# A change to a kernel

A Trainium2 kernel in raw Bass. Each change is traced through the code before it is run; then its result is given, and at the end why.

## The kernel

This version passes the check below. Parts that the changes do not touch are left out, as marked.

~~~python
import concourse.bass as bass
from concourse import mybir
from contextlib import ExitStack
import math
import struct
F32 = mybir.dt.float32
F16 = mybir.dt.float16
BF16 = mybir.dt.bfloat16
I32 = mybir.dt.int32
ALU = mybir.AluOpType
ACT = mybir.ActivationFunctionType
AX = mybir.AxisListType
def wait(engine, semaphore, value):
    if not isinstance(value, int) or value > 0:
        engine.wait_ge(semaphore, value)
def flamingo_kernel(nc, x, ctx_in, mask, g_xattn, g_ffn,
                    wv0, wk0, wq0, wo0, bo0, gate_w, sh_gate, sh_up, sh_down, rt_gate, rt_up, rt_down,
                    wq1, bq1, wkv1, bkv1, wo1, bo1, w_gate, w_up, w_down, out):
    B, S, E = x.shape
# ... lines 20 to 23 left out
    KC = 12
    KP = S2 // KC
    ROWS = H * S
    NTOK = B * S
    TT = NTOK // 128
    HALF = NTOK // 2
    G = 4
    HG = H // G
    GC = HG * S
    T0 = 8
    R0 = 2 * S
    HALF_ROWS = ROWS // 2
# ... lines 36 to 39 left out
    T1 = ROWS // 128
# ... lines 41 to 54 left out
    EARLY = (B - 2) * S // 128
    ctx = ExitStack()
    with ctx:
# ... lines 58 to 60 left out
        def sem(name):
            if name not in sems:
                sems[name] = ctx.enter_context(nc.semaphore(name))
            return sems[name]
        ident = sb("ident", [128, 128])
        ident16 = sb("ident16", [128, 128], F16)
# ... lines 67 to 114 left out
        c_in = [sb(f"c_in{p}", [KP, KC, E]) for p in range(2)]
# ... lines 116 to 124 left out
        at = [0]
        def carve(shape, dt=F32):
            size = 1
            for n in shape[1:]:
                size *= n
            words = size if dt in (F32, I32) else (size + 1) // 2
            t = region[0:shape[0], at[0]:at[0] + words]
            at[0] += words
            assert at[0] <= REGION, at[0]
            if dt is not F32:
                t = t.bitcast(dt)
            if len(shape) > 2:
                dims = [f"d{n}" for n in range(len(shape) - 1)]
                t = t.rearrange(f"p ({' '.join(dims)}) -> p {' '.join(dims)}", **dict(zip(dims, shape[1:])))
            return t
        q0_flat = carve([97, B * ROWS + 128 - R0], F16)
        q0 = q0_flat[:, 0:B * ROWS].rearrange("q (b r) -> q b r", b=B)
        c_stack = [carve([97, G, KC, 128], F16) for _ in range(2)]
        hole_at = at[0]
        u0 = carve([128, 2, 2, R0])
        out0_w = carve([128, 4, 128])
        c_sum = [carve([KP, 8, 32]) for _ in range(2)]
        any_row = [carve([KP, S]) for _ in range(2)]
        u_raw = [carve([128, R0]) for _ in range(2)]
        inv_b = carve([128, R0])
        sum_3 = carve([KP, 3, E])
        sum_1 = carve([KP, E])
# ... lines 152 to 158 stand in the diff
        mask_bias = [m[:, 0:S2].rearrange("q (c k) -> q c k", c=KC) for m in mask_flat]
        before_p0 = at[0]
        p0 = carve([KP, KC, HALF_ROWS])
        after_p0 = at[0]
        c_pv = [carve([KP, KC, 8, 32]) for _ in range(2)]
        sum_6 = carve([KP, 6, E])
        spread_w = carve([128, 4, 32])
        at[0] = before_p0
# ... lines 167 to 173 left out
        at[0] = 0
# ... lines 175 to 179 left out
        queries_dead = at[0]
        d_w = carve([128, NE + 1, IC, 128])
        g_split = carve([128, NE + 1, 2, INNER0], F16)
        u_split = carve([128, NE + 1, 2, INNER0], F16)
        scores_dead = at[0]
        d_split = carve([128, NE + 1, 2, IC, 128], F16)
        at[0] = 0
        q1 = carve([128, 2, B, ROWS], F16)
# ... lines 188 to 198 stand in the diff
        u1 = carve([128, 2, ROWS])
        at[0] = before_p1
        a1_w = carve([128, H, 128])
        xs_split = carve([128, 2, NTOK], F16)
        xn_split = carve([128, 2, NTOK], F16)
        x_exp = [carve([128, 2, 512], F16) for _ in range(2)]
        hot_mask = [carve([128, 512], F16) for _ in range(2)]
        silu0 = carve([128, 2, 512])
        act0 = carve([128, 2, 512])
        act_split = [carve([128, 2, 512], F16) for _ in range(3)]
# ... lines 209 to 212 left out
        halves1 = [t.bitcast(F16).rearrange("p (n c k) -> p n c k", n=2, c=KC)
                   for t in (u_flat[:, tern_words:tern_words + KC * 128], wg_sb[:].rearrange("p n j h -> p (n j h)"))]
        w_tern, w_tern_t = (t.bitcast(BF16).rearrange("p (n j h) -> p n j h", n=3, j=JC)
                            for t in (g_flat[:, words:words + words // 2], u_flat[:, 0:words // 2]))
        at[0] = 0
        xq = carve([128, TT, E], BF16)
        xq_t = carve([128, TT, 128], BF16)
        hq = carve([128, 2, INNER1], BF16)
        hq_t = carve([128, 2, JC, 128], BF16)
# ... lines 222 to 227 stand in the diff
        T_BANK = 6
        def score_banks1(par, t):
            first = 3 * ((t + par) % 2)
            return bank[:, first:first + 3, 0:4 * KP]
        def pair(u):
            return bank[:, 3 + 2 * (u % 2):5 + 2 * (u % 2), :]
        def pair_flat(u, dt=F32):
            t = pair(u).rearrange("p a b -> p (a b)")
            return t if dt is F32 else t.bitcast(dt)
        def pair_chunks(u, cols):
# ... lines 238 to 244 left out
        def wait_ring0(pe, b, par, *what):
            k, at_b, at_par = RING0.index(what) - 2, b, par
            while True:
# ... lines 248 to 256 left out
                kind, n = RING0[k][:2]
# ... lines 258 to 263 left out
                elif kind == "prep":
                    pe.wait_ge(sem(f"ct_done0_{n}"), at_b + 2)
# ... lines 266 to 274 left out
        def wait_apart(engine, name, *waits):
            for semaphore, count in waits:
                wait(engine, semaphore, count)
            engine.sem_inc(sem(f"passed_{name}"), 1)
# ... lines 279 to 286 left out
        def per_use(b, par, n):
            if isinstance(b, int):
                return ((b - par) // 2 + 1) * n
            return (b - par) * (n // 2) + n
# ... lines 291 to 301 left out
        assert EARLY == TT - 1
        def in_bank_7(t):
            return bank[:, 7, 128 * (t % 4):128 * (t % 4 + 1)]
        def load(engine, name, pairs):
# ... lines 306 to 335 stand in the diff
            grp = 0 if t < GROUPS1[1][0] else 1
            first = GROUPS1[grp][0]
            if t == first:
                wait_apart(sp, "sp", (sem("pv_done1"), 4 * (b - 1) + 2 * grp + 2))
            wait_apart(sp, "sp", (sem("low_done1"), b * T1 + t + 1))
            sp.dma_start_transpose(p1[grp][:, 1, :, 128 * (t - first):128 * (t - first + 1)],
                                   halves1[(t + par) % 2][:, 1].rearrange("p c k -> p (c k)"))\
                .then_inc(turned1(b, par, t)[0], 16)
        def sync_inverse_out1(sp, b, par, grp):
            a, z = GROUPS1[grp]
            wait_apart(sp, "sp", (sem("inverse_row1"), 2 * b + grp + 1))
            sp.dma_start(inverse_rows[par, 128 * a:128 * z].rearrange("(t p) -> t p", p=128), inverse_row[0:z - a, :])\
                .then_inc(sem("inverse_out1"), 16)
        def sync_inverse_back1(sp, b, par, grp):
            a, z = GROUPS1[grp]
            wait_apart(sp, "sp", (sem("inverse_out1"), (2 * b + grp + 1) * 16))
            wait_apart(sp, "sp", (sem("u_scaled1"), 2 * b + grp))
            sp.dma_start(x_norm_t[:, 128 * a:128 * z],
# ... lines 354 to 362 stand in the diff
            load(sp, "in_x", [(x_tok[:], x.rearrange("b s e -> (b s) e").rearrange("(t p) e -> p t e", p=128))])
# ... lines 364 to 372 stand in the diff
                    load(sp, "in_w1", [(wo1_sb[:], wo1.rearrange("e (k p) -> e k p", p=128)),
                                       (wq1_sb[:], wq1.rearrange("(k p) e -> p k e", p=128))])
                    kv = wkv1.rearrange("(k two part d) e -> two part d k e", two=2, part=2, d=D1)
                    for two in range(2):
# ... lines 377 to 414 stand in the diff
            sync_inverse_out1(sp, B - 1, 1, 1)
            sync_inverse_back1(sp, B - 1, 1, 1)
# ... lines 417 to 427 left out
        def pool_high1(pool, b, par, t):
# ... lines 429 to 438 stand in the diff
                pool.memset(m[:], 0.0).then_inc(sem("const_0"), 1)
# ... lines 440 to 443 left out
            for m in (ident, ident16, ident_b):
# ... lines 445 to 462 left out
            pool.memset(c_split0[:], 0.0).then_inc(sem("pad0"), 1)
            for e in range(NE):
                pool.memset(expert_id[:, e:e + 1], float(e - NE)).then_inc(sem("const"), 1)
            for p in range(2):
# ... lines 467 to 475 stand in the diff
            def mask0(b, par):
                wait_apart(pool, "pool", (sem("mask_in"), (b + 1) * 32), (sem("max_done0"), (b - 1) * T0),
                           (sem("st0"), (b - 1) * (2 * NP)))
                pool.tensor_scalar(mask_bias[par][:], mask_in[:].rearrange("q (p c) -> q c p", c=KC),
                                   0.0, NEG, ALU.is_equal, ALU.mult).then_inc(sem("mask_done"), 1)
            def context_pv0(b, par):
                wait_apart(pool, "pool", (sem(f"ctx_in0_{par}"), per_use(b, par, 16)), (sem("pv_done0"), 2 * (b - 1)),
                           (sem("pv_const"), 4))
                pool.tensor_copy(c_pv[par][:, :, :, 1:17], c_in[par][:].rearrange("p c (j d) -> p c j d", d=16))\
                    .then_inc(sem("c_pv0"), 1)
            def context_sum0(b, par):
                pool.tensor_tensor(sum_6[:], c_in[par][:, 0:6, :], c_in[par][:, 6:12, :], ALU.add).then_inc(sem("sum_step0"), 1)
# ... lines 488 to 492 left out
                pool.tensor_tensor(c_sum[par][:, :, 1:17], sum_1[:].rearrange("p (j d) -> p j d", d=16),
                                   sum_3[:, 2, :].rearrange("p (j d) -> p j d", d=16), ALU.add).then_inc(sem("c_sum0"), 1)
# ... lines 495 to 524 left out
            def low_weights(third):
                part = slice(3 * third, 3 * third + 3)
                for n, (w, split) in enumerate(((g_w, g_split), (u_w, u_split))):
                    pool.wait_ge(sem("gu_high"), 2 * third + n + 1)
                    pool.tensor_tensor(split[:, part, 1, :], w[:, part, :], split[:, part, 0, :], ALU.subtract)\
                        .then_inc(sem("gu_low"), 1)
# ... lines 531 to 537 stand in the diff
                pool.wait_ge(sem("hot_mask"), r + 1)
# ... lines 539 to 549 left out
            pool_rstd(pool, 3, 2 * TT + 4, (4, TT))
# ... lines 551 to 558 stand in the diff
        def pe_norm_t(pe, layer):
            pe.wait_ge(sem("ln_norm"), TT * (layer + 1))
            wait(pe, sem("const"), 1)
# ... lines 562 to 568 left out
        def pe_norm_half(pe, tiles):
            pe.wait_ge(sem("ln_norm"), TT * 2 + tiles[-1] + 1)
            for t in tiles:
# ... lines 572 to 578 stand in the diff
                                 c_stack[par][0:96, t // 2, 4 * k:4 * k + 4, 0:KP], start=True, stop=True)
            last.then_inc(sem("scores0"), 1)
        def pe_neg0(pe, b, par, h, place):
            pe.wait_ge(sem("negc0"), b * 2 + (h + 1))
            for t in range(4):
                last = pe.matmul(place[:, 0, R0 * t:R0 * (t + 1)], negc[:, t:t + 1].broadcast_to((R0, 128)), ident16[0:R0, 0:R0],
                                 start=True, stop=True)
            if h == 0:
                last = pe.matmul(place[:, 1, 0:S], none_valid[:].broadcast_to((R0, 128)), ident16[0:R0, 0:S],
                                 start=True, stop=True)
            last.then_inc(sem("neg_turned0"), 1)
        def pe_st0(pe, b, par, h, i):
# ... lines 591 to 594 left out
            for n in range(2):
# ... lines 596 to 599 left out
                for g in range(2):
                    rows = HALF_ROWS * h + GC * g
# ... lines 602 to 604 left out
        def pe_pv0(pe, b, par, h, i):
            if i == 0:
                wait(pe, sem("u_raw0"), b * 2 + h)
                pe.wait_ge(sem("c_sum0"), b + 1)
# ... lines 609 to 630 left out
        def pe_prep0(pe, b, n, place):
            pe.wait_ge(sem("low0"), b + 1)
            if isinstance(b, int) and b == 0 and n == 0:
                pe.wait_ge(sem("const"), 3)
# ... lines 635 to 648 stand in the diff
            return bank[:, T_BANK, :].bitcast(F16)[:, 0:UC * 128]
        def pe_turn1(pe, b, par, t, u, after_proj=False):
            if u == 0:
                pe.wait_ge(sem("high_done1"), b * T1 + t + 1)
            wait(pe, sem("high_copied1"), 2 * (b * T1 + t) + u)
            if after_proj:
                pe.wait_ge(sem("block_done1"), b)
            if isinstance(b, int) and b == B - 1 and t in (3, 4) and u == 0:
                pe.wait_ge(sem("residual"), 2 * TT + (4 if t == 3 else EARLY))
            for c in range(UC):
                last = pe.transpose(turned_half1()[:, 128 * c:128 * (c + 1)], halves1[(t + par) % 2][:, 0, UC * u + c, :],
                                    ident16[:])
# ... lines 661 to 668 left out
            return bank[0:4, T_BANK, 384:512]
# ... lines 670 to 690 stand in the diff
            a, z = GROUPS1[grp]
            cols = 128 * (z - a)
            if first == 0:
                for t in (z - 2, z - 1):
                    pe.wait_ge(*turned1(b, par, t))
                pe.wait_ge(sem("high_copied1"), 2 * (b * T1 + z))
                wait(pe, sem("u_scaled1"), 2 * b + grp)
                if grp == 0:
# ... lines 699 to 705 stand in the diff
        @block.tensor
        def _(pe):
            pe_norm_t(pe, 0)
            pe.wait_ge(sem("diag"), 3)
            pe.matmul(bank[:, 2, 0:E], block_diag[:, 0, :], block_diag[:, 1, :], start=True, stop=True)\
                .then_inc(sem("w0_made"), 1)
            pe.wait_ge(sem("in_w0"), 32)
            pe.transpose(bank[:, 3, 0:E], wo0_sb[:], ident[:]).then_inc(sem("w0_made"), 1)
            pe.wait_ge(sem("ln_t"), 2)
            pe.wait_ge(sem("w0_place"), G)
            for n in range(2 * H):
# ... lines 717 to 722 left out
                if n == 8:
                    pe.wait_ge(sem("w0_place"), G + 4)
# ... lines 725 to 784 left out
            def heads4(two, k, n, lhs, rhs, name):
                rows = slice(64 * two, 64 * two + 64)
# ... lines 787 to 795 left out
            pe.wait_ge(sem("residual"), TT)
# ... lines 797 to 802 left out
            for t in range(TT):
                last = pe.matmul(bank[:, 2, NE * t:NE * (t + 1)], x_norm_t[:, 128 * t:128 * (t + 1)],
# ... lines 805 to 817 stand in the diff
            def hot_rows(n):
                half, e = n // (NE + 1), n % (NE + 1)
                if e < NE:
                    a, z = FFN_HALVES[half]
                    r = half * NE + e
                    wait(pe, sem("hot_mask"), r)
# ... lines 824 to 844 left out
                last = pe.matmul(bank[:, 7, 2 * k:2 * k + 2], wk1_sb[:, k, :], bq1_pad[:, k, :], start=True, stop=True)
# ... lines 846 to 852 stand in the diff
                half, e = n // (NE + 1), n % (NE + 1)
# ... lines 854 to 863 left out
                wait(pe, sem("act0"), m - 1)
# ... lines 865 to 905 left out
            def layer1(b, par, first, last):
                for t in range(T1):
# ... lines 908 to 912 left out
                    has_turn = not (first and t == 0)
                    proj = t == T1 - 1 and par == 0 and not first
                    if t >= 5:
                        product = (b, par, 0, 3 * (t - 5), 3 * (t - 4))
                    elif t < 2:
                        product = (b - 1, 1 - par, 0, 3 * (t + 2), 3 * (t + 3))
# ... lines 919 to 934 stand in the diff
                    elif has_turn:
                        pe_turn1(pe, *turn, 0)
                    if has_product:
                        pe_pv1(pe, *product[:4], middle)
                    if has_turn:
                        pe_turn1(pe, *turn, 0 if proj else 1, proj)
                    if has_product and middle < product[4]:
                        pe_pv1(pe, *product[:3], middle, product[4])
                    if proj:
                        pe_turn1(pe, *turn, 1)
                    if last and t in (3, 4):
                        pe.wait_ge(sem("high_copied1"), 2 * (b * T1 + t))
# ... lines 947 to 953 left out
            def up1(t):
                wait(pe, sem("act1"), t - 1)
# ... lines 956 to 959 left out
            def down1(t):
# ... lines 961 to 969 left out
                wait(pe, sem("final"), t - 1)
                if t == 1:
                    pe.wait_ge(sem("residual"), 3 * TT)
# ... lines 973 to 992 left out
        def act_norm_t(act, layer):
            for n in range(2):
                act.wait_ge(sem("ln_turned"), TT * layer + (4 if n == 0 else TT))
                cols = 512 if n == 0 else NTOK - 512
                act.copy(x_norm_t[:, 512 * n:512 * n + cols], bank[:, n, 0:cols]).then_inc(sem("ln_t"), 1)
# ... lines 998 to 1001 left out
        def act_u0(act, b, par, h):
# ... lines 1003 to 1006 left out
            act.copy(u_raw[h][:], bank[:, U_BANK, 0:R0]).then_inc(sem("u_raw0"), 1)
# ... lines 1008 to 1015 left out
        def act_exp1(act, b, par, t):
            act.wait_ge(sem("max_done1"), b * T1 + t + 1)
            wait(act, sem("low_done1"), b * T1 + t - 1)
            wait(act, sem("inv_done1"), (b - 1) * T1 + t + 1)
            act.activation(e_row[(t + par) % 2][:].rearrange("p (a k) -> p a k", a=3), score_banks1(par, t), ACT.Exp,
                           bias=neg_shift[:, t:t + 1], accum_out=row_sum[:, t:t + 1]).then_inc(sem("exp_done1"), 1)
        def act_high1(act, b, par, t, u):
            grp = 0 if t < GROUPS1[1][0] else 1
            at = t - GROUPS1[grp][0]
            act.wait_ge(sem("turned_high1"), 2 * (b * T1 + t) + u + 1)
            if at == 0:
                wait(act, sem("pv_done1"), 4 * (b - 1) + 2 * grp + u + 1)
            act.copy(p1[grp][:, 0, UC * u:UC * (u + 1), 128 * at:128 * (at + 1)],
                     turned_half1().rearrange("p (c r) -> p c r", c=UC)).then_inc(sem("high_copied1"), 1)
        def act_inverse1(act, b, grp):
            act.wait_ge(sem("inverse_turned1"), 2 * b + grp + 1)
# ... lines 1032 to 1049 stand in the diff
        def _(act):
            def load_table(function):
# ... lines 1052 to 1072 left out
            act.copy(wo0_t[:], bank[:, 3, 0:E]).then_inc(sem("w0_sb"), 1)
            for n in range(2 * H):
# ... lines 1075 to 1078 left out
                if n == 10:
                    act.wait_ge(sem("w0_made"), 3)
                    act.copy(out0_w[:].rearrange("p a e -> p (a e)"), bank[:, 4, :]).then_inc(sem("w0_sb"), 1)
# ... lines 1082 to 1094 left out
            def gu_high(third):
                part = slice(3 * third, 3 * third + 3)
                for w, split in ((g_w, g_split), (u_w, u_split)):
                    act.copy(split[:, part, 0, :], w[:, part, :]).then_inc(sem("gu_high"), 1)
# ... lines 1099 to 1107 left out
            for n in range(2):
                act.copy(wo1_t[:, 4 * n:4 * n + 4, :].rearrange("p a b -> p (a b)"), bank[:, 3 + n, :]).then_inc(sem("w1_t"), 1)
            def heads_out(dst, two, k, n, name, scale):
                act.activation(dst[:].rearrange("p (k two) e -> p two k e", two=2)[:, two, 4 * k:4 * k + 4, :],
                               bank[:, n, :].rearrange("p (k e) -> p k e", k=4), ACT.Copy, scale=scale).then_inc(sem(name), 1)
# ... lines 1113 to 1119 stand in the diff
                heads_out(out1_w, two, k, n, "heads_sb", 1.0)
            act.wait_ge(sem("top"), 1)
# ... lines 1122 to 1131 left out
            for n in range(2):
                cols = 512 if n == 0 else NTOK - 512
# ... lines 1134 to 1136 left out
            for a, z in FFN_HALVES:
                act.copy(xs_split[:, 0, a:z], bank[:, 5 if a == 0 else 6, 0:z - a]).then_inc(sem("xs_t"), 1)
            def hot_mask_out(n):
                half, e = n // (NE + 1), n % (NE + 1)
                if e < NE:
# ... lines 1142 to 1144 left out
                    wait(act, sem("x_exp"), r - 1)
                    act.copy(hot_mask[r % 2][:, 0:z - a], bank[:, 0, 0:z - a]).then_inc(sem("hot_mask"), 1)
            def act_high(m):
                a, z = FFN_HALVES[m // (UNITS0 // 2)]
                act.wait_ge(sem("act0"), m + 1)
                wait(act, sem("down0"), m - 2)
                act.copy(act_split[m % 3][:, 0, 0:z - a], act0[:, m % 2, 0:z - a]).then_inc(sem("act_high"), 1)
# ... lines 1152 to 1167 left out
            act.copy(xn_split[:, 0, :], x_norm_t[:]).then_inc(sem("xn_t"), 1)
            for m in range(UNITS0):
                a, z = FFN_HALVES[m // (UNITS0 // 2)]
                act.wait_ge(sem("up0"), 2 * m + 1)
                wait(act, sem("act0"), m - 1)
# ... lines 1173 to 1180 left out
                if m in (19, 21):
                    for n in ((0, 1), (2,))[(m - 19) // 2]:
                        act.wait_ge(sem("w_turned"), n + 1)
                        act.copy(w_tern_t[:, n].rearrange("p a b -> p (a b)"), tern_turned(n)).then_inc(sem("w_t"), 1)
# ... lines 1185 to 1195 left out
                if n == 1:
                    block_out(1)
# ... lines 1198 to 1209 stand in the diff
                    if proj:
                        act_block1(act, b)
# ... lines 1212 to 1228 left out
            act.copy(xq_t[:, 0:EARLY].rearrange("p a b -> p (a b)"), bank[:, 4, 0:64 * EARLY].bitcast(BF16)).then_inc(sem("xq_t"), 1)
            def turned_h(t):
                act.wait_ge(sem("hq_turned"), t + 1)
                wait(act, sem("down1"), t - 1)
                if t == LATE_AT:
                    act.copy(xq_t[:, TT - 1, :], bank[:, 4 + t % 2, 256:320].bitcast(BF16)).then_inc(sem("xq_t"), 1)
                act.copy(hq_t[:, t % 2].rearrange("p a b -> p (a b)"), bank[:, 4 + t % 2, 0:256].bitcast(BF16))\
                    .then_inc(sem("hq_t"), 1)
            for t in range(TT):
                act.wait_ge(sem("up1"), 2 * t + 1)
                wait(act, sem("act1"), t - 1)
# ... lines 1240 to 1248 left out
        def dve_stats(dve, layer, tiles):
            for t in tiles:
                if layer == 0:
                    dve.wait_ge(sem("in_x"), 16)
                else:
                    dve.wait_ge(sem("residual"), TT * (layer - 1) + t + 1)
                dve.bn_stats(stats[:, t, :], x_tok[:, t, :]).then_inc(sem("ln_stats"), 1)
            for t in tiles:
                dve.wait_ge(sem("ln_stats"), TT * layer + t + 1)
                dve.bn_aggr(mean_var[:, t, :], stats[:, t, :]).then_inc(sem("ln_var"), 1)
        def dve_norm(dve, number, tiles):
            dve.wait_ge(sem("ln_rstd"), number + 1)
            for t in tiles:
                dve.tensor_scalar(x_norm[:, t, :], x_tok[:, t, :], mean_var[:, t, 0:1], rstd[:, t:t + 1],
                                  ALU.subtract, ALU.mult).then_inc(sem("ln_norm"), 1)
        def dve_residual(dve, turned, gate, tiles, where):
            dve.wait_ge(sem("block_turned"), turned)
            for t in tiles:
                dve.scalar_tensor_tensor(x_tok[:, t, :], where(t), tanh_g[:, gate:gate + 1], x_tok[:, t, :],
                                         ALU.mult, ALU.add).then_inc(sem("residual"), 1)
# ... lines 1269 to 1277 left out
        def dve_neg0(dve, b, par, h, place):
# ... lines 1279 to 1286 left out
            if h == 0:
                wait(dve, sem("pv_done0"), (b - 1) * 2)
                dve.tensor_copy(any_row[par][:], place[0:KP, 1, 0:S]).then_inc(sem("any_row0"), 1)
        def dve_inv0(dve, b, h, place):
            dve.wait_ge(sem("spread0"), b * 2 + (h + 1))
# ... lines 1292 to 1302 stand in the diff
            dve.tensor_reduce(neg_max[:, t:t + 1], score_banks1(par, t), AX.XY, ALU.max, negate=True)\
                .then_inc(sem("raw_max1"), 1)
            dve.wait_ge(sem("raw_max1"), b * T1 + t + 1)
            wait(dve, sem("exp_done1"), (b - 1) * T1 + t + 1)
# ... lines 1307 to 1310 left out
        def dve_scale1(dve, b, par, grp):
            a, z = GROUPS1[grp]
            dve.wait_ge(sem("pv_done1"), b * 4 + 2 * grp + 2)
            dve.wait_ge(sem("inverse1"), (b * 2 + grp + 1) * 16)
            if grp == 0 and par == 0:
                wait(dve, sem("projected1"), b)
            dve.tensor_tensor(u1[:, par, 128 * a:128 * z], bank[:, U_BANK, 0:128 * (z - a)], x_norm_t[:, 128 * a:128 * z],
                              ALU.mult).then_inc(sem("u_scaled1"), 1)
        def dve_low1(dve, b, par, t):
# ... lines 1320 to 1324 left out
            dve.tensor_tensor(half[:, 1, :, 0:KP], e_row[(t + par) % 2][:].rearrange("p (c k) -> p c k", c=KC),
                              half[:, 0, :, 0:KP], ALU.subtract).then_inc(sem("low_done1"), 1)
        @block.vector
        def _(dve):
# ... lines 1329 to 1360 left out
            for p in range(2):
                dve.memset(c_pv[p][:, :, :, 0:1], 1.0).then_inc(sem("pv_const"), 1)
                dve.memset(c_sum[p][:, :, 0:1], float(KC)).then_inc(sem("pv_const"), 1)
            for n in range(2 * H):
                h, half = n // 2, n % 2
                dve.wait_ge(sem("q0_high"), n + 1)
                low = q0[64:96, 8 * half:8 * half + 8, S * h:S * (h + 1)]
# ... lines 1368 to 1374 stand in the diff
            dve_neg0(dve, 0, 0, 0, pair(0))
            dve_max0(dve, 0, 0, 4)
            def layer0(b, par, first, last):
                for h in range(2):
# ... lines 1379 to 1382 left out
                    if not first:
# ... lines 1384 to 1416 left out
            dve.wait_ge(sem("route"), 6)
# ... lines 1418 to 1425 stand in the diff
                    .then_inc(sem("xs_t"), 1)
            for third in range(3):
                part = slice(3 * third, 3 * third + 3)
                dve.wait_ge(sem("d_high"), third + 1)
                dve.scalar_tensor_tensor(d_split[:, part, 1].rearrange("p e c h -> p e (c h)"),
                                         d_w[:, part].rearrange("p e c h -> p e (c h)"), W_SCALE,
                                         d_split[:, part, 0].rearrange("p e c h -> p e (c h)"), ALU.mult, ALU.subtract)\
# ... lines 1433 to 1437 left out
            def act_low(m):
                a, z = FFN_HALVES[m // (UNITS0 // 2)]
                dve.wait_ge(sem("act_high"), m + 1)
                dve.tensor_tensor(act_split[m % 3][:, 1, 0:z - a], act0[:, m % 2, 0:z - a], act_split[m % 3][:, 0, 0:z - a],
                                  ALU.subtract).then_inc(sem("act_low"), 1)
# ... lines 1443 to 1468 left out
            for m in range(UNITS0):
# ... lines 1470 to 1476 left out
                wait(dve, sem("act_low"), m - 1)
# ... lines 1478 to 1487 left out
            for n in range(2 * H):
# ... lines 1489 to 1491 left out
                dve.scalar_tensor_tensor(q1[:, 1][part], bank[:, n % 4, 0:HALF].rearrange("p (b s) -> p b s", s=S),
                                         q_bias[:, h:h + 1], q1[:, 0][part], ALU.add, ALU.subtract).then_inc(sem("q1_low"), 1)
# ... lines 1494 to 1498 left out
            for half in halves1:
                for n in range(2):
                    dve.memset(half[:, n, :, KP:128], 0.0).then_inc(sem("const_set"), 1)
# ... lines 1502 to 1522 left out
            def quantise(call, a, z):
# ... lines 1524 to 1537 left out
                dve.tensor_tensor(x, x, scale.unsqueeze(2).broadcast_to((128, z - a, E)), ALU.mult).then_inc(sem("xq_s"), 1)
# ... lines 1539 to 1551 left out
            for t in range(TT):
# ... lines 1553 to 1576 left out
                wait(dve, sem("hq_turned"), t - 1)
# ... lines 1578 to 1599 left out
~~~

## The check

Each version is built for the chip and then run in the instruction-level simulator with its race detector on. The run must end, and the outputs must be finite and agree with the reference within bounds. A version can fail by a data race, a semaphore race, a deadlock, NaN or inf, wrong values, a read of memory that it has not written, or a refusal by the build. The simulator fills memory that was never written with NaN and refuses most reads of bytes that still belong to an earlier tile.

## Change 1, to the kernel above

~~~diff
--- before.py
+++ after.py
@@ -152,7 +152,7 @@
         split_at = B * ROWS + H * 128
         assert at[0] <= split_at
         at[0] = split_at
-        c_split0 = carve([128, KC, G, 2, 32], F16)
+        c_split0 = carve([128, KC, 2, G, 32], F16)
         c_t0 = carve([128, 2, KC, 128], F16)
         mask_in = carve([R0, S2], I32)
         mask_flat = [carve([R0, S2 + 4], BF16) for _ in range(2)]
@@ -188,11 +188,11 @@
         out1_w = carve([128, H, 128])
         assert queries_dead <= (B - 3) * ROWS // 2 and scores_dead <= hole_at
         assert at[0] == split_at
-        c_split1 = carve([128, 2, KC, E], F16)
-        c_keep1 = [carve([128, 2, KC, E], F16)[0:KP],
+        c_split1 = carve([128, KC, 2, E], F16)
+        c_keep1 = [carve([128, KC, 2, E], F16)[0:KP],
                    g_w[:].rearrange("p e i -> p (e i)")[0:KP, 0:KC * E].bitcast(F16)
-                   .rearrange("p (n c e) -> p n c e", c=KC, n=2)]
-        c_t1 = [carve([128, 2, KC, 128], F16) for _ in range(2)]
+                   .rearrange("p (c n e) -> p c n e", c=KC, n=2)]
+        c_t1 = [carve([128, KC, 2, 128], F16) for _ in range(2)]
         GROUPS1 = [(0, 4), (4, T1)]
         before_p1 = at[0]
         p1 = [carve([128, 2, KC, 128 * (b - a)], F16) for a, b in GROUPS1]
@@ -222,6 +222,7 @@
         silu1 = carve([128, 2, INNER1])
         act1 = carve([128, 2, INNER1])
         inverse_row = place[0:4].rearrange("p g d -> p (g d)")
+        split_rows = nc.dram_tensor("split_rows", [B, KP, KC, 2, E], F16, kind="Internal").ap()
         inverse_rows = nc.dram_tensor("inverse_rows", [2, ROWS], F32, kind="Internal").ap()
         bank = ctx.enter_context(nc.psum_tensor("bank", [128, 8, 512], F32))
         U_BANK = 7
@@ -306,30 +307,31 @@
             for dst, src in pairs:
                 few = src.shape[-1] * src.shape[0] <= 1024 or len(src.shape) == 2 and src.shape[1] <= 8
                 engine.dma_start(dst, src, allow_slow_non_contiguous=few).then_inc(sem(name), 16)
-        def sync_load_context(sp, layer, b, par):
-            if layer == 0:
-                wait_apart(sp, "sp", (sem("low0"), b - 1))
-                wait_apart(sp, "sp", (sem("c_sum0"), b - 1))
-            else:
-                wait_apart(sp, "sp", (sem("split_done1"), b - 1))
-            sp.dma_start(c_in[par][:], ctx_in[b].rearrange("(p c) e -> p c e", c=KC))\
-                .then_inc(sem(f"ctx_in{layer}_{par}"), 16)
+        def sync_load_context(sp, b, par):
+            wait_apart(sp, "sp", (sem("low0"), b - 1))
+            wait_apart(sp, "sp", (sem("c_sum0"), b - 1))
+            sp.dma_start(c_in[par][:], ctx_in[b].rearrange("(p c) e -> p c e", c=KC)).then_inc(sem(f"ctx_in0_{par}"), 16)
         def sync_load_mask(sp, b):
             wait_apart(sp, "sp", (sem("mask_done"), b))
             for two in range(2):
                 sp.dma_start(mask_in[two * S:(two + 1) * S, :], mask[b, 0]).then_inc(sem("mask_in"), 16)
         def sync_stack(sp, b, par):
             wait_apart(sp, "sp", (sem("st0"), (b - 1) * (2 * NP)))
-            for g in range(G):
-                if g % 2 == 0:
-                    wait_apart(sp, "sp", (sem(f"ct_done0_{g // 2}"), b + 1))
-                rows = 64 * (g % 2)
-                sp.dma_start(c_stack[par][0:64, g], c_t0[rows:rows + 64, g // 2]).then_inc(sem(f"stack{par}_{g}"), 16)
-                sp.dma_start(c_stack[par][64:96, g], c_t0[rows:rows + 32, g // 2]).then_inc(sem(f"stack{par}_{g}"), 16)
+            for n in range(2):
+                wait_apart(sp, "sp", (sem(f"ct_done0_{n}"), b + 1))
+                for g in range(G):
+                    for at in ((0, 64), (32,))[n]:
+                        sp.dma_start(c_stack[par][at:at + 32, g], c_t0[32 * g:32 * g + 32, n])\
+                            .then_inc(sem(f"stack{par}_{g}"), 16)
+        def sync_split_out(sp, b):
+            wait_apart(sp, "sp", (sem("low0"), b + 1))
+            sp.dma_start(split_rows[b], c_split0[0:KP].rearrange("p c n g d -> p c n (g d)")).then_inc(sem("split_out0"), 16)
+        def sync_split_in(sp, b):
+            wait_apart(sp, "sp", (sem("c_turned1"), 16 * b))
+            sp.dma_start(c_split1[0:KP], split_rows[b]).then_inc(sem("split_in1"), 16)
         def sync_keep(sp, b, par):
-            wait_apart(sp, "sp", (sem("split_done1"), b + 1))
             wait_apart(sp, "sp", (sem("pv_done1"), 4 * (b - 1)))
-            sp.dma_start(c_keep1[par], c_split1[0:KP]).then_inc(sem("kept1"), 16)
+            sp.dma_start(c_keep1[par], split_rows[b]).then_inc(sem("kept1"), 16)
         def turned1(b, par, t):
             return sem(f"turned1_{(t + par) % 2}"), 56 * (b - par) + 16 * ((T1 * par + t) // 2 + 1)
         def sync_turn1(sp, b, par, t):
@@ -354,9 +356,9 @@
                          inverse_rows[par, 128 * a:128 * z].unsqueeze(0).broadcast_to((128, 128 * (z - a))))\
                 .then_inc(sem("inverse1"), 16)
         def sync_turn_context1(sp, b, par):
-            wait_apart(sp, "sp", (sem("split_done1"), b + 1))
+            wait_apart(sp, "sp", (sem("split_in1"), 16 * (b + 1)))
             wait_apart(sp, "sp", (sem("scores1"), (b - 1) * T1))
-            sp.dma_start_transpose(c_t1[par].rearrange("p n c k -> p (n c) k"), c_split1.rearrange("p n c e -> p (n c e)"))\
+            sp.dma_start_transpose(c_t1[par].rearrange("p c n k -> p (c n) k"), c_split1.rearrange("p c n e -> p (c n e)"))\
                 .then_inc(sem("c_turned1"), 16)
         @block.sync
         def _(sp):
@@ -364,9 +366,9 @@
             for n, w in enumerate((wq0, wk0, wv0)):
                 sp.dma_start(w8[:, n, :], w.unsqueeze(0).broadcast_to((H, D0, D0))).then_inc(sem("in_w8"), 16)
             load(sp, "in_w0", [(wo0_sb[:], wo0), (bo0_col[:], bo0.rearrange("(e o) -> e o", o=1))])
-            sync_load_context(sp, 0, 0, 0)
+            sync_load_context(sp, 0, 0)
             sync_load_mask(sp, 0)
-            sync_load_context(sp, 0, 1, 1)
+            sync_load_context(sp, 1, 1)
             def layer0(b, par, first, last):
                 if last:
                     sp.wait_ge(sem("st0"), (B - 3) * 2 * NP)
@@ -377,38 +379,42 @@
                         load(sp, "in_w1", [(wk1_sb[64 * two:64 * two + 64], kv[two, 0]),
                                            (wv1_sb[64 * two:64 * two + 64], kv[two, 1])])
                 else:
+                    sync_split_out(sp, b + 1)
                     if not (isinstance(b, int) and b + 2 >= B):
-                        sync_load_context(sp, 0, b + 2, par)
+                        sync_load_context(sp, b + 2, par)
                     sync_stack(sp, b + 1, 1 - par)
                     if not (isinstance(b, int) and b + 2 >= B):
                         sync_load_mask(sp, b + 2)
+            sync_split_out(sp, 0)
             sync_stack(sp, 0, 0)
             sync_load_mask(sp, 1)
             batches(sp, layer0)
-            sp.wait_ge(sem("c_sum0"), B)
-            sync_load_context(sp, 1, 0, 0)
-            sync_load_context(sp, 1, 1, 1)
+            sp.wait_ge(sem("split_out0"), 16 * B)
+            sp.wait_ge(sem("ct_turned0"), 2 * B)
+            sync_split_in(sp, 0)
             sp.wait_ge(sem("st0"), B * 2 * NP)
             load(sp, "in_down0", [
                 (d_w[:, 0:NE].rearrange("p e c h -> p (e c) h"), rt_down.rearrange("e (c p) h -> p (e c) h", p=128)),
                 (d_w[:, NE], sh_down.rearrange("(c p) h -> p c h", p=128))])
+            sync_turn_context1(sp, 0, 0)
+            sync_split_in(sp, 1)
             sp.wait_ge(sem("w_tern"), 3)
             sync_keep(sp, 0, 0)
             def layer1(b, par, first, last):
-                if not (isinstance(b, int) and b + 2 >= B):
-                    sync_load_context(sp, 1, b + 2, par)
+                if not last:
+                    sync_turn_context1(sp, b + 1, 1 - par)
                 for t in range(T1):
                     sync_turn1(sp, b, par, t)
                     if t == 1 and not first:
                         sync_inverse_out1(sp, b - 1, 1 - par, 1)
                     if t == 2 and not first:
                         sync_inverse_back1(sp, b - 1, 1 - par, 1)
+                    if t == 4:
+                        sync_inverse_out1(sp, b, par, 0)
                     if t == 5:
-                        sync_inverse_out1(sp, b, par, 0)
-                    if t == 6:
                         sync_inverse_back1(sp, b, par, 0)
-                    if t == 2 and not last:
-                        sync_turn_context1(sp, b + 1, 1 - par)
+                    if t == 3 and not (isinstance(b, int) and b + 2 >= B):
+                        sync_split_in(sp, b + 2)
                     if t == GROUPS1[1][0] and not last:
                         sync_keep(sp, b + 1, 1 - par)
             batches(sp, layer1)
@@ -429,10 +435,6 @@
             wait_apart(pool, "pool", (sem("exp_done1"), b * T1 + t + 1), (sem("turned_high1"), 2 * (b * T1 + t - 1)))
             pool.tensor_copy(halves1[(t + par) % 2][:, 0, :, 0:KP], e_row[(t + par) % 2][:].rearrange("p (c k) -> p c k", c=KC))\
                 .then_inc(sem("high_done1"), 1)
-        def pool_context1(pool, b, par):
-            pool.wait_ge(sem("high1"), b + 1)
-            pool.tensor_tensor(c_split1[0:KP, 1], c_in[par][:], c_split1[0:KP, 0], ALU.subtract)\
-                .then_inc(sem("split_done1"), 1)
         @block.gpsimd
         def _(pool):
             for m in (bq1_pad, ident, ident16, ident_b, expert_row, spread_w, row_of):
@@ -467,9 +469,10 @@
                 pool.memset(mask_flat[p][:, S2:S2 + 4], 0.0).then_inc(sem("pad0"), 1)
             pool.wait_ge(sem("pad0"), 3)
             def split0(b, par):
-                wait_apart(pool, "pool", (sem(f"ctx_in0_{par}"), per_use(b, par, 16)), (sem("ct_turned0"), 2 * b))
+                wait_apart(pool, "pool", (sem(f"ctx_in0_{par}"), per_use(b, par, 16)), (sem("ct_turned0"), 2 * b),
+                           (sem("split_out0"), 16 * b))
                 source = c_in[par][:].rearrange("p c (g d) -> p c g d", g=G)
-                high, low = c_split0[0:KP, :, :, 0, :], c_split0[0:KP, :, :, 1, :]
+                high, low = c_split0[0:KP, :, 0], c_split0[0:KP, :, 1]
                 pool.tensor_copy(high, source).then_inc(sem("high0"), 1)
                 pool.wait_ge(sem("high0"), b + 1)
                 pool.tensor_tensor(low, source, high, ALU.subtract).then_inc(sem("low0"), 1)
@@ -531,7 +534,6 @@
             low_weights(0)
             low_weights(1)
             pool_rstd(pool, 1, TT, (0, TT))
-            pool_context1(pool, 0, 0)
             low_weights(2)
             def expert_tokens(r):
                 a, z = FFN_HALVES[r // NE]
@@ -551,8 +553,6 @@
             def layer1(b, par, first, last):
                 for t in range(T1):
                     pool_high1(pool, b, par, t)
-                    if t == 2 and not last:
-                        pool_context1(pool, b + 1, 1 - par)
             batches(pool, layer1)
             pool_rstd(pool, 4, 3 * TT, (0, EARLY))
             pool_rstd(pool, 5, 3 * TT + EARLY, (EARLY, TT))
@@ -572,7 +572,7 @@
                 pe.transpose(in_bank_7(t), x_norm[:, t, :], ident[:]).then_inc(sem("ln_turned"), 1)
         def pe_rows0(pe, b, par, t):
             if t % 2 == 0:
-                pe.wait_ge(sem(f"stack{par}_{t // 2}"), per_use(b, par, 32))
+                pe.wait_ge(sem(f"stack{par}_{t // 2}"), per_use(b, par, 48))
             wait(pe, sem("max_done0"), b * T0 + t)
             for k in range(3):
                 last = pe.matmul(bank[:, k, 0:4 * KP], q0_flat[0:96, bass.ds(b * ROWS + R0 * t, 128)],
@@ -635,14 +635,8 @@
             into = place.rearrange("p a b -> p (a b)").bitcast(F16)
             for c in range(KC):
                 last = pe.transpose(into[:, 128 * c:128 * (c + 1)],
-                                    c_split0[:, c, 2 * n:2 * n + 2].rearrange("p g two d -> p (g two d)"), ident16[:])
+                                    c_split0[:, c, n].rearrange("p g d -> p (g d)"), ident16[:])
             last.then_inc(sem("ct_turned0"), 1)
-        def pe_prep(pe):
-            for n in range(2):
-                pe.wait_ge(sem("split_done1" if n else "high1"), 1)
-                for c in range(KC):
-                    last = pe.transpose(pair_flat(n, F16)[:, 128 * c:128 * (c + 1)], c_split1[:, n, c, :], ident16[:])
-                last.then_inc(sem("ct_turned1"), 1)
         def projected1():
             return bank[:, T_BANK, 0:2 * S]
         def turned_half1():
@@ -670,21 +664,17 @@
         def pe_inverse1(pe, b, par, grp):
             a, z = GROUPS1[grp]
             pe.wait_ge(sem("inv_done1"), b * T1 + z)
-            pe.wait_ge(sem("high_copied1"), 2 * (b * T1 + (T1 if grp == 1 else GROUPS1[0][1])))
-            if grp == 0 and isinstance(b, int) and b == B - 1:
-                pe.wait_ge(sem("residual"), 2 * TT + EARLY)
+            pe.wait_ge(sem("high_copied1"), 2 * (b * T1 + (T1 - 1 if grp == 1 and not (isinstance(b, int) and b == B - 1)
+                                                            else T1 if grp == 1 else 3)))
             pe.transpose(inverse_turned()[0:z - a], row_inv[:, par, a:z], ident[:]).then_inc(sem("inverse_turned1"), 1)
         def pe_scores1(pe, b, par, t):
             if t == 0:
-                if isinstance(b, int) and b == 0:
-                    pe.wait_ge(sem("ct_done1"), 2)
-                else:
-                    pe.wait_ge(sem("c_turned1"), b * 16)
+                pe.wait_ge(sem("c_turned1"), 16 * (b + 1))
             wait(pe, sem("exp_done1"), b * T1 + t - 1)
             for k in range(3):
                 for ql, cl in ((0, 0), (0, 1), (1, 0)):
                     last = pe.matmul(score_banks1(par, t)[:, k, :], q1[:, ql, b, 128 * t:128 * (t + 1)],
-                                     c_t1[par][:, cl, 4 * k:4 * k + 4, 0:KP],
+                                     c_t1[par][:, 4 * k:4 * k + 4, cl, 0:KP],
                                      start=(ql == 0 and cl == 0), stop=(ql == 1))
             last.then_inc(sem("scores1"), 1)
         def pe_pv1(pe, b, par, grp, first, end):
@@ -699,7 +689,7 @@
                     pe.wait_ge(sem("kept1"), (b + 1) * 16)
             for c in range(first, end):
                 for cl, pl in ((0, 0), (0, 1), (1, 0)):
-                    last = pe.matmul(bank[:, U_BANK, 0:cols], c_keep1[par][:, cl, c, :], p1[grp][0:KP, pl, c, :],
+                    last = pe.matmul(bank[:, U_BANK, 0:cols], c_keep1[par][:, c, cl, :], p1[grp][0:KP, pl, c, :],
                                      start=(c == 0 and cl + pl == 0), stop=(c == KC - 1 and cl == 1))
                 if c in (UC - 1, KC - 1):
                     last.then_inc(sem("pv_done1"), 1)
@@ -805,13 +795,11 @@
                                  gate_w_sb[:], start=True, stop=True)
             last.then_inc(sem("logits"), 1)
             pe.wait_ge(sem("heads_sb"), 8)
-            pe_prep(pe)
             pe.wait_ge(sem("one_hot"), 1)
             for t in range(TT):
                 last = pe.transpose(bank[0:NE, t // 4, 128 * (t % 4):128 * (t % 4 + 1)], one_hot[:, t, :], ident[:])
             last.then_inc(sem("hot_turned"), 1)
             pe.wait_ge(sem("x_scored"), 1)
-            pe.wait_ge(sem("ct_done1"), 1)
             for t in range(TT):
                 last = pe.transpose(in_banks_56(t), x_norm[:, t, :], ident[:])
             last.then_inc(sem("xs_turned"), 1)
@@ -846,7 +834,6 @@
             for k in range(8):
                 last = pe.matmul(bank[:, 7, H:H + 1], wo1_t[:, k, :], bv1_col[:, k:k + 1], start=(k == 0), stop=(k == 7))
             last.then_inc(sem("w1_bias"), 1)
-            pe.wait_ge(sem("ct_done1"), 2)
             pe.wait_ge(sem("xs_t"), 4)
             for m in range(UNITS0):
                 n, ic = m // IC, m % IC
@@ -919,16 +906,16 @@
                     else:
                         product = (b - 1, 1 - par, 1, 4 * (t - 2), 4 * (t - 1))
                     has_product = t >= 5 or not first
-                    middle = product[4] if t == 1 else product[3] + (3 if t == 5 else 2)
-                    if t == 1 and not first:
+                    middle = product[4] if t == 1 else product[3] + (3 if t in (0, 4) else 2)
+                    if t == 0 and not first:
                         pe_inverse1(pe, b - 1, 1 - par, 1)
-                    if t == 5:
+                    if t == 4:
                         pe_inverse1(pe, b, par, 0)
-                    if t in (1, 5) and has_product:
+                    if t in (0, 4) and has_product:
                         pe_pv1(pe, *product[:4], product[3] + 1)
                         product = (*product[:3], product[3] + 1, product[4])
-                    if t in (1, 5) and (t == 5 or not first):
-                        pe.wait_ge(sem("inverse_row1"), 2 * b + t // 5)
+                    if t == 4 or t == 0 and not first:
+                        pe.wait_ge(sem("inverse_row1"), 2 * b + t // 4)
                     if proj:
                         pe.wait_ge(sem("high_copied1"), 2 * (b * T1 + t - 1))
                         pe_proj1(pe, b)
@@ -1032,18 +1019,11 @@
             wait(act, sem("inverse_out1"), (2 * b + grp) * 16)
             a, z = GROUPS1[grp]
             act.copy(inverse_row[0:z - a], inverse_turned()[0:z - a]).then_inc(sem("inverse_row1"), 1)
-        def act_split1(act, b, par):
-            act.wait_ge(sem(f"ctx_in1_{par}"), per_use(b, par, 16))
-            if not (isinstance(b, int) and b == 0):
-                act.wait_ge(sem("ct_turned1"), 2)
-                wait(act, sem("c_turned1"), 16 * (b - 1))
-                act.wait_ge(sem("kept1"), 16 * b)
-            act.copy(c_split1[0:KP, 0], c_in[par][:]).then_inc(sem("high1"), 1)
         def act_context0(act, b, par, n, place):
             act.wait_ge(sem("ct_turned0"), 2 * b + n + 1)
             if not (isinstance(b, int) and b == 0):
-                for g in (2 * n, 2 * n + 1):
-                    act.wait_ge(sem(f"stack{1 - par}_{g}"), per_use(b - 1, 1 - par, 32))
+                for g in range(G):
+                    act.wait_ge(sem(f"stack{1 - par}_{g}"), per_use(b - 1, 1 - par, 48))
             act.copy(c_t0[:, n].rearrange("p c k -> p (c k)"),
                      place.rearrange("p a b -> p (a b)").bitcast(F16)[:, 0:KC * 128]).then_inc(sem(f"ct_done0_{n}"), 1)
         @block.scalar
@@ -1113,7 +1093,6 @@
             for i, (k, two, n) in enumerate(((0, 0, 7), (0, 1, 2), (1, 0, 0), (1, 1, 1))):
                 act.wait_ge(sem("heads_made"), i + 1)
                 heads_out(a1_w, two, k, n, "heads_sb", SCALE1)
-            act_split1(act, 0, 0)
             act_norm_t(act, 1)
             for i, (k, two, n) in enumerate(((0, 0, 3), (0, 1, 4), (1, 0, 5), (1, 1, 6))):
                 act.wait_ge(sem("heads_made"), i + 5)
@@ -1198,12 +1177,10 @@
             load_table(ACT.Exp)
             def layer1(b, par, first, last):
                 for t in range(T1):
-                    if t == 1 and not first:
+                    if t == 0 and not first:
                         act_inverse1(act, b - 1, 1)
-                    if t == 5:
+                    if t == 4:
                         act_inverse1(act, b, 0)
-                    if t == 1 and not last:
-                        act_split1(act, b + 1, 1 - par)
                     turn = (b, par, t - 1) if t > 0 else (b - 1, 1 - par, T1 - 1)
                     has_turn = not (first and t == 0)
                     proj = t == T1 - 1 and par == 0 and not first
@@ -1292,11 +1269,11 @@
             if not (isinstance(b, int) and b == 0 and h == 0):
                 dve.wait_ge(sem("u_done0"), b * 2 + h)
             dve.reciprocal(inv_b[:], place[:, 0, 0:R0]).then_inc(sem("inv0"), 1)
-        def dve_context(dve, layer, halves):
+        def dve_context(dve, halves):
             for n in halves:
-                dve.wait_ge(sem(f"ct_turned{layer}"), n + 1)
-                dve.tensor_copy((c_t0 if layer == 0 else c_t1[0])[:, n].rearrange("p c k -> p (c k)"),
-                                pair_flat(n, F16)[:, 0:KC * 128]).then_inc(sem(f"ct_done0_{n}" if layer == 0 else "ct_done1"), 1)
+                dve.wait_ge(sem("ct_turned0"), n + 1)
+                dve.tensor_copy(c_t0[:, n].rearrange("p c k -> p (c k)"),
+                                pair_flat(n, F16)[:, 0:KC * 128]).then_inc(sem(f"ct_done0_{n}"), 1)
         def dve_max1(dve, b, par, t):
             dve.wait_ge(sem("scores1"), b * T1 + t + 1)
             wait(dve, sem("max_done1"), (b - 1) * T1 + t + 1)
@@ -1368,7 +1345,7 @@
                 dve.tensor_tensor(low, bank[64:96, n % 3, 0:HALF].rearrange("p (b s) -> p b s", s=S), low,
                                   ALU.subtract).then_inc(sem("q0_low"), 1)
                 if n == 20:
-                    dve_context(dve, 0, (0, 1))
+                    dve_context(dve, (0, 1))
             dve.wait_ge(sem("const_set"), 4)
             for t in range(4):
                 dve_max0(dve, 0, 0, t)
@@ -1418,8 +1395,6 @@
             dve.wait_ge(sem("ln_turned"), 2 * TT)
             dve.tensor_tensor(x_norm[:], x_norm[:], score[:].unsqueeze(2).broadcast_to((128, TT, E)), ALU.mult)\
                 .then_inc(sem("x_scored"), 1)
-            dve_context(dve, 1, (1,))
-            dve_context(dve, 1, (0,))
             dve.wait_ge(sem("xs_t"), 2)
             for a, z in FFN_HALVES:
                 dve.tensor_tensor(xs_split[:, 1, a:z], bank[:, 5 if a == 0 else 6, 0:z - a], xs_split[:, 0, a:z], ALU.subtract)\
~~~

### Trace

1. Hunks in order.
- `c_split0` becomes [128, KC, 2, G, 32]. `c_split1`, `c_keep1` and `c_t1` become chunk-major.
- New DRAM tensor `split_rows`.
- SP: layer-1 context loads go. `sync_stack` issues three DMAs per g. `sync_split_out` and `sync_split_in` are new, and `sync_keep` reads DRAM.
- `sync_turn_context1` waits on `split_in1`.
- SP layer 0 and layer 1 orders change; inverse out/back for group 0 move from t=5/6 to t=4/5.
- Pool: `pool_context1` goes and `split0` gains a wait on `split_out0`.
- PE: `pe_rows0` waits 48, `pe_prep` goes, `pe_inverse1` has new waits, `pe_scores1` waits `c_turned1`, and the inverse slots move from t=1/5 to t=0/4.
- ACT: `act_split1` goes, `act_context0` waits on all four g, inverse slots move. DVE: `dve_context` serves layer 0 only.

2. Do the stacks hold the same rows? `pe_prep0` transposes `c_split0[:, c, n]`, so `c_t0[32g+d, n]` holds the high part for n=0 and the low part for n=1. `for at in ((0, 64), (32,))[n]` puts high at rows 0 and 64, low at 32. The old slices gave high, low, high. Three DMAs of 16 make 48, which both `per_use(..., 48)` waits ask for in full. `at` is local to `sync_stack`, so `carve` keeps its own list.

3. Can `c_t0` be overwritten while a stack reads it? `act_context0` for b waits on `stack{1-par}_{g}` for every g at batch b-1, which covers both n. The stack of b-1 needs `ct_done0_n` at b, already given. No circle is visible.

4. Can `split0` overwrite rows still being copied out? `(sem("split_out0"), 16 * b)` holds `split0(b)` until copy b-1 has landed. `sync_split_out(b)` waits `low0` at b+1, so only one copy is in flight and 16·b has one meaning. For b=0 the wait is empty; b=1 needs 16, issued by SP in its prologue. In the loop, SP at batch b waits `low0` b+2, needing context b+1, which was loaded one trip earlier. Pool's full layer-0 order is left out. The copies number B: batch 0 in the prologue, then b+1 for each batch but the last.

5. `c_split1` lies on `c_split0` bytes (`assert at[0] == split_at`), with the same size, 12·256 halves. Before `sync_split_in(sp, 0)` SP waits `split_out0` 16·B and `ct_turned0` 2·B, which are the remaining readers. Rows KP and up keep the Pool memset's zeros, so the transpose reads written bytes.

6. `c_t1[0]` falls on old layer-0 mask storage. Its DMA transpose is issued after `sp.wait_ge(sem("st0"), B * 2 * NP)`, when layer-0 scores are finished; exact lengths depend on S2, which is left out. Transpose block (c n) lands at `c_t1[:, c, n]`, matching `c_t1[par][:, 4 * k:4 * k + 4, cl, 0:KP]`.

7. Layer-1 ring. `split_in(1)` waits `c_turned1` 16, and turn 1 waits `split_in1` 32. At b=0, t=3, `split_in(2)` waits 32 from turn 1. A middle b repeats this one batch on. `c_t1[1-par]` is overwritten after `scores1` reaches b·T1, that is, after batch b-1. Each semaphore has one DMA in flight. `sync_keep` reads DRAM after the 16·B wait and overwrites only after `pv_done1` 4(b-1). All transposes are on SP, so the two-stream hazard in the Trainium skill's DMA page does not arise.

8. Removed layer-0-to-1 steps: the `ct_done1` waits protected the PSUM pairs that `pe_prep` filled. With `pe_prep` gone, banks 5 and 6 have their earlier head readers covered by `heads_sb` 8.

9. The moved inverse. T1 is 7, from 56 = 16·T1/2. PE at t=4 has issued turns through tile 2, so `high_copied1` 2(b·T1+3) covers all of them. At t=0, turns through tile 5 of b-1 are issued, so T1-1 fits. `inverse_row1` 2b + t//4 gives 2b+1 and 2b, both right, and comes before the next turn. The product split at t=0 is chunks 6..7, 7..9; at t=4 it is 8..9, 9..11, 11..12; at t=1, 9..12. No chunk is lost. ACT's inverse at t=4 needs `inverse_out1` 32·b, issued by SP at t=1. That closes the counts.

10. What did the removed `pe.wait_ge(sem("residual"), 2 * TT + EARLY)` protect? In the last batch, `if last and t in (3, 4)` first waits `high_copied1` 2(b·T1+t), then goes into left-out lines. `pe_turn1`, which writes `T_BANK`, waits `residual` 2·TT+4 for tile 3 and 2·TT+EARLY for tile 4. Those waits only make sense if at the end of t=3 PE fills bank 6 with four token tiles for `dve_residual`, and after t=4 with the remaining two. Four 128-column tiles fill all 512 columns.

11. Last batch, b=B-1, t=4: `pe_inverse1(pe, b, par, 0)` now comes before tile 3's `pe_turn1`. Its target is `bank[0:4, T_BANK, 384:512]`. Its waits are `inv_done1` b·T1+4 and `high_copied1` 2(b·T1+3); the latter PE had already passed before filling the bank. Neither mentions `residual`. The 2·TT+4 wait comes later, in the turn. Formerly, at t=5, the inverse carried its own residual wait.

12. Could anything else order it? `inv_done1` for tile 3 would help only if the instruction giving it follows the four residual reads on the same queue. DVE's layer-1 loop is left out, so this cannot be settled. ACT's `high_copied1` says nothing of DVE's residual reads. The product chunk comes after the inverse. On the printed lines, PE writes partitions 0–3 of bank 6 while DVE may read that bank, in the same columns as tile 3. The Trainium skill's PSUM page calls two engines in one bank and quadrant a collision, and asks for a semaphore by bank.

13. Weighing: the DRAM path, the layouts, the new counts and the shifted products close. The open fault is the group-0 inverse of the last batch, writing bank 6 with no residual wait. It would appear as an unordered PE write against a DVE read. It rests partly on unseen DVE order, which could supply the edge by chance of placement; otherwise nothing else printed fails. Keeping the old count at t=4 would have blocked, since the last two tiles are not yet turned, which explains its removal but not the missing smaller wait. The forecast is a data race.

Verdict before the run: it fails with a data race (chance of passing: 42 in 100).

### Result

The version failed with a semaphore race.

~~~text
SemaphoreRace: SP (I-326) increments semaphore 130:kept1 from 16 to 32 and is not ordered after PE (I-4262)'s wait for it >= 16, which can be met by SP (I-297) (incremented it to 16) and also by this update: on hardware the wait may pass after either.
~~~

## Trying a fix

SP's copy I-326 raises kept1 from 16 to 32, while PE's wait I-4262 asks for 16, which I-297 supplied. These fit `sync_keep(sp, 0, 0)` and batch 1's `sync_keep`. For b=1 the surviving `pv_done1` wait is 4·0, so empty. The change deleted `split_done1`, b+1; behind it `act_split1` had waited for `kept1` 16·b. Step 7's claim of one DMA in flight fails here: the copies may finish in either order. A repair can put copy b after copy b-1's completion; a wait in `sync_keep` serves every batch without waiting for PE. Separately, steps 10 to 12 point to the moved inverse: before tile 3's turn it likely needs `residual` 2·TT+4, the smaller form of its deleted wait.

~~~diff
--- before.py
+++ after.py
@@ -331,4 +331,5 @@
             sp.dma_start(c_split1[0:KP], split_rows[b]).then_inc(sem("split_in1"), 16)
         def sync_keep(sp, b, par):
+            wait_apart(sp, "sp", (sem("kept1"), 16 * b))
             wait_apart(sp, "sp", (sem("pv_done1"), 4 * (b - 1)))
             sp.dma_start(c_keep1[par], split_rows[b]).then_inc(sem("kept1"), 16)
@@ -667,4 +668,6 @@
             pe.wait_ge(sem("high_copied1"), 2 * (b * T1 + (T1 - 1 if grp == 1 and not (isinstance(b, int) and b == B - 1)
                                                             else T1 if grp == 1 else 3)))
+            if grp == 0 and isinstance(b, int) and b == B - 1:
+                pe.wait_ge(sem("residual"), 2 * TT + 4)
             pe.transpose(inverse_turned()[0:z - a], row_inv[:, par, a:z], ident[:]).then_inc(sem("inverse_turned1"), 1)
         def pe_scores1(pe, b, par, t):
~~~

Copy b is now issued only after 16·b has arrived, so its increment follows every increment PE's earlier wait counted; for b=0 the wait is empty. Only older copies supply the count, so no circle arises. The residual wait asks what tile 3's turn asks a few instructions later; a deadlock would need DVE's unseen residual to hang on the inverse. Another fault in left-out layer-1 order remains the larger risk. Chance of passing: 77 in 100.

The patched version passed the check.

The run confirms that the patched version passes; it was not run on a chip. The `kept1` wait cures the reported race and gives up overlap between two keep copies. One semaphore per parity, as `turned1` uses, could keep that overlap. The `residual` wait adds order that rests on left-out lines, as the try's "likely" admits. No run tested that hunk alone, so its need is not proven.

## Why change 1 failed

The rule behind the message decides: an increment that a wait did not count must be ordered after that wait, or after the increments that the wait counted. Before the change, ACT's wait reached SP through `high1` and `split_done1`, which supplied the second order. The Trainium skill's DMA page agrees: two DMAs in flight on one semaphore can fill the count before the first has landed. A chip could therefore multiply stale `c_keep1[0]` bytes. Not run; copy 0's early issue makes it unlikely.

The trace in hindsight. Step 7 went wrong: "Each semaphore has one DMA in flight." It checked when the buffer may be overwritten and assumed that the same wait orders the increments. For b=1 the count 4(b-1) is zero, and for a later b it shows only that PE is done with batch b-2. PE's wait for copy b-1 comes at t=5 of batch b-1, while SP issues copy b at t=4, so the order is missing for every b from 1 on. Step 8 looked only at the `ct_done1` waits among the removed ones, though the deleted `act.wait_ge(sem("kept1"), 16 * b)` was printed in the diff.

The finding of steps 10 to 13, an inverse written into bank 6 without a residual wait, is neither confirmed nor refuted: the message names `kept1` only, and the patched version adds both waits at once. Step 13's "otherwise nothing else printed fails" was false, and its forecast of a data race named the wrong kind of failure.

To carry over. When a change deletes a wait on a DMA's semaphore, even on a third engine, check with the first batch numbers that the next DMA raising that semaphore is still issued only after the earlier count was waited for. With two buffers in turn, a reuse wait reaches back two copies and is empty for the second copy, so by itself it does not order a count that successive copies share.
